# A change to a kernel

A Trainium2 kernel in raw Bass. Each change is traced through the code before it is run; then its result is given, and at the end why.

## The inputs

From the reference program:

~~~python
kernel_name = 'mk_flamingo_gated_d4_seqx_r4_7c7bfb'
~~~

The reference program's inputs, by name, type and shape:

~~~text
x: float32 [4, 512, 256]
ctx_1024: float32 [4, 1024, 256]
mask_BxSxS2_bf1: bool [4, 512, 1024]
g_xattn: float32 [4]
g_ffn: float32 [4]
L0_xattn_wq: float32 [256, 256]
L0_xattn_bq: float32 [256]
L0_xattn_wk: float32 [256, 256]
L0_xattn_bk: float32 [256]
L0_xattn_wv: float32 [256, 256]
L0_xattn_bv: float32 [256]
L0_xattn_wo: float32 [256, 256]
L0_xattn_bo: float32 [256]
L0_ffn_w1: float32 [1024, 256]
L0_ffn_b1: float32 [1024]
L0_ffn_w2: float32 [256, 1024]
L0_ffn_b2: float32 [256]
L1_xattn_Wq: float32 [16, 256, 16]
L1_xattn_bq: float32 [16, 16]
L1_xattn_Wk: float32 [16, 256, 16]
L1_xattn_bk: float32 [16, 16]
L1_xattn_Wv: float32 [16, 256, 16]
L1_xattn_bv: float32 [16, 16]
L1_xattn_Wo: float32 [256, 256]
L1_xattn_bo: float32 [256]
L1_ffn_kernel: bfloat16 [256, 256]
L1_ffn_input_scale: float32 [1]
L1_ffn_kernel_scale: float32 [1]
L1_ffn_bias: bfloat16 [256]
L2_xattn_W: float32 [256, 256]
L2_xattn_b: float32 [256]
L2_ffn_W_r: float32 [256, 256]
L2_ffn_W_k: float32 [256, 256]
L2_ffn_W_v: float32 [256, 256]
L2_ffn_mu_r: float32 [256]
L2_ffn_mu_k: float32 [256]
L3_xattn_Wq: float32 [256, 256]
L3_xattn_bq: float32 [256]
L3_xattn_Wk: float32 [256, 256]
L3_xattn_bk: float32 [256]
L3_xattn_Wv: float32 [256, 256]
L3_xattn_bv: float32 [256]
L3_xattn_Wo: float32 [256, 256]
L3_xattn_bo: float32 [256]
L3_ffn_Wqkv: float32 [6, 256, 3072]
L3_ffn_q_scale: float32 [6, 64]
L3_ffn_k_scale: float32 [6, 64]
L3_ffn_Wo: float32 [6, 1024, 256]
L3_ffn_ln_g: float32 [6, 256]
L3_ffn_ln_b: float32 [6, 256]
L3_ffn_W1: float32 [6, 256, 1364]
L3_ffn_b1: float32 [6, 1364]
L3_ffn_W2: float32 [6, 682, 256]
L3_ffn_b2: float32 [6, 256]
~~~

## The kernel

This version passes the check below. Parts that the changes do not touch are left out, as marked.

~~~python
from contextlib import ExitStack
import numpy as np
import concourse.bass as bass
from concourse import mybir
ALU = mybir.AluOpType
ACT = mybir.ActivationFunctionType
AX = mybir.AxisListType
F32 = mybir.dt.float32
F32R = mybir.dt.float32r
BF16 = mybir.dt.bfloat16
FP8 = mybir.dt.float8e4
U8 = mybir.dt.uint8
I32 = mybir.dt.int32
P = 128
B, S, S2, D = 4, 512, 1024, 256
C = D // P
H = 16
HD = D // H
QT = S // P
KT = S2 // P
G4 = H // 4
FF0 = 1024 // P
PAD = 8
ROW = PAD + S
EPS = 1e-5
MASKED = -1e30
PIECE = S // 4
PAIRS = [(0, 0), (0, 1), (0, 2), (1, 0), (1, 1), (2, 0)]
STACK = len(PAIRS) * HD
DEPTH, LHD, WIN = 6, 64, 64
INNER = H * LHD
HID = int(D * 4 * 2 / 3)
HT = -(-HID // P)
VECS = {}
_n = 0
for _name, _w in (
    [("L0_bq", 2), ("L0_bk", 2), ("L0_bo", 2), ("L0_b1", FF0), ("L0_b2", 2),
     ("L1_bq", 2), ("L1_bk", 2), ("L1_bo", 2), ("L2_b", 2), ("mu_r", 2), ("mu_k", 2),
     ("L3_bq", 2), ("L3_bk", 2), ("L3_bo", 2), ("g_x", 4), ("g_f", 4), ("s_in", 1), ("s_k", 1)]
# ... lines 40 to 44 left out
N_VECS = _n
def bc(ap, axis, n):
    dims = [list(d) for d in ap.ap]
    return bass.AP(ap.tensor, ap.offset, dims[:axis] + [[0, n]] + dims[axis:])
class Order:
    def __init__(self, parts):
        self.parts, self.count, self.nth, self.place, self.now = list(parts), {}, {}, {}, 0
        for i, (stage, u) in enumerate(self.parts):
            assert (stage, u) not in self.nth, (stage, u)
            self.count[stage] = self.count.get(stage, 0) + 1
            self.nth[stage, u] = self.count[stage]
            self.place[stage, u] = i
    def walk(self):
        for self.now, (stage, u) in enumerate(self.parts):
            yield stage, u
    def at(self, stage, u):
        assert self.place[stage, u] <= self.now, (stage, u, self.parts[self.now])
        return self.nth[stage, u]
def plan(order, slots, opens, closes):
    free, held, got, turns = [(s, None) for s in slots], {}, {}, {}
    for p in order.parts:
        for key in opens(p):
            slot, before = free.pop(0)
            turns[slot] = turns.get(slot, 0) + 1
            got[key] = (slot, before, turns[slot])
            held[key] = slot
        for key, signal in closes(p):
            free.append((held.pop(key), (signal, order.nth[p])))
    assert not held, held
    return got
class Waiting:
    def __init__(self, engine):
        self.engine, self.met = engine, {}
    def wait_ge(self, sem, value):
        if self.met.get(sem.name, 0) < value:
            self.engine.wait_ge(sem, value)
            self.met[sem.name] = value
class Steps:
    def __init__(self, waits, sem):
        self.waits, self.sem, self.n = waits, sem, 0
    def __call__(self, instruction):
        self.n += 1
        instruction.then_inc(self.sem, 1)
    def join(self):
        self.waits.wait_ge(self.sem, self.n)
LAG = 20
UNITS = [(L, b) for L in (0, 1, 3) for b in range(B)]
GROUPS = [(L, b, g) for L, b in UNITS for g in range(G4)]
CHUNKS = [(0, 0, 512, C), (0, 512, 512, C), (1, 0, D, FF0)]
def first_order():
    turn = {}
    def put(t, *parts):
        turn.setdefault(t, []).extend(parts)
    for n in range(len(GROUPS)):
        u = GROUPS[n]
        put(16 * n - 12 if n > 2 else -1, ("st", u))
    for n, (L, b) in enumerate(UNITS):
        for i in range(64):
            g, h, qt = i // 16, i % 16 // 4, i % 4
            put(64 * n + i, ("M", (L, b, g, h, qt)))
            put(64 * n + i + LAG, ("E", (L, b, g, h, qt)))
        for g in range(G4):
            t = 64 * n + 16 * g
            if L == 1:
                put(t + 16, ("sha", (L, b, g)))
            put(t + 17, ("sh", (L, b, g)))
            for k in range(KT // 2):
                put(t + LAG + 4 * k + 5, ("PV", (L, b, g, k)))
            put(t + LAG + 19, ("T", (L, b, g)))
            for i in range(QT):
                put(t + LAG + 20 + i, ("R", (L, b, g, i)))
        for k in range(KT // 2):
            put(64 * n + LAG - 10 + 4 * k if n else -1, ("va", (L, b, k)))
        put(64 * n + LAG + 73, ("wo", (L, b, 0)))
        put(64 * n + LAG + 75, ("wo", (L, b, 1)))
        if L == 1:
            put(64 * n - 16, ("ml", (b, 0)), ("ml", (b, 1)))
            for i in range(4):
                put(64 * n - 4 + i, ("mc", (b, i)), ("ml", (b, i + 2)))
                put(64 * n + 7 + LAG + 4 * i - 20, ("mc", (b, 4 + i)), *([("ml", (b, 6 + i))] if i < 2 else []))
    def norm(L, b):
        return [[("ln1", (L, b))], [], [("ln2", (L, b))], [("ln3", (L, b))]]
    def project(L, b):
        u = (L, b)
        out = [[("cx", u)]] + norm(L, b)
        for j in range(7):
            out.append([("pj", (L, b, j))] * (j < 6) + [("pk", (L, b, j - 1))] * (j > 0))
        return out
    def forward0(b):
        return (norm("f0", b) + [[("f0a", (b, i)), ("f0a", (b, i + 1))] for i in range(0, FF0, 2)]
                + [[]] + [[("f0b", (b, m))] for m in range(C)])
    def forward1(b):
        return norm("f1", b) + [[("q1", (b, c))] for c in range(C)] + [[]] + [[("m1", (b, m))] for m in range(C)]
    def single(b):
        out = [[("xl", b)]] + norm("x2", b) + [[("ep", (b, m, n))] for m in range(C) for n in range(3)]
        out += [[("s2", (b, 0))], [], [("s3", (b, 0))]]
        for qt in range(QT):
            out += [[("t2", (b, qt))]]
            if qt + 1 < QT:
                out += [[("s2", (b, qt + 1))]]
            out += [[("v2", (b, qt))]]
            if qt + 1 < QT:
                out += [[("s3", (b, qt + 1))]]
        return out
    def forward2(b):
        return (norm("f2", b) + [[("mx", b)]] + [[("k2", (b, m))] for m in range(C)] + [[]]
                + [[(s, (b, m))] for m in range(C) for s in ("r2", "r3")])
    def last_norm(b):
        return [[("kp", b)]] + norm("n", b) + [[("cp", b)]]
    def middle(b):
        return forward1(b) + single(b) + forward2(b)
    loads = {2: [("wl", "L1_o")], 5: [("wl", "L2_ff"), ("wl", "L2_att"), ("qw", 0)], 6: [("wl", "L3_o")]}
    fill = {0: [[("bz", c)] for c in range(3)], 2: forward0(0), 3: forward0(1), 4: forward0(2), 5: forward0(3),
            6: middle(0), 7: middle(1), 8: middle(2), 9: middle(3), 10: last_norm(0), 11: last_norm(1)}
    put(-3, ("wl", "L0_att"), ("wl", "L0_o"), ("wl", "L0_ff"))
    turns = [(-3, x) for x in project(0, 0)]
    for n in range(len(UNITS)):
        if n + 1 < len(UNITS):
            t0 = 64 * n + LAG + 3
            L, b = UNITS[n + 1]
            if b == 0:
# ... lines 166 to 169 left out
        turns.append((64 * n + 63, loads.get(n, [])))
    turns += [(64 * 12 + LAG + 20, x) for b in (2, 3) for x in last_norm(b)]
    for t, x in turns:
        put(t, *x)
    return Order(p for t in sorted(turn) for p in turn[t])
def first_part(nc, a, at, s):
    tensor, vector, scalar, gpsimd, sync = nc.tensor, nc.vector, nc.scalar, nc.gpsimd, nc.sync
    PE, V, A, G, SP = at.PE, at.V, at.A, at.G, at.SP
    X, gates, vec, sm, psum, tokens = at.X, at.gates, at.vec, at.sm, at.psum, at.tokens
    ident, ident_b, ones_mean = at.ident, at.ident_b, at.ones_mean
    order = first_order()
    S_ = {name: s(name) for name in (
        "ln1_pe ln1_dve ln1_act ln2_pe ln2_dve ln2_pool ln3_pe ln3_dve half_set pj_pe pj_f pj_act pj_pool pk_act pk_pool va_pe va_dve mc_dve M_pe M_dve sha_dve "
        "sh_pe sh_dve E_pe E_act PV_pe T_act R_dve T_pool wo_pe wo_act wo_dve bz_abs bz_pe bz_mean bz_sign bz_dve bz_end "
        "f0a_pe f0a_act f0b_pe f0b_act f0b_dve qw_dve q1_dve m1_pe m1_dve ep_pe ep_act s2_pe s2_dve s2_act s3_dve t2_pe t2_act "
        "v2_pe v2_dve mx_dve k2_pe k2_dve k2_act r2_pe r2_dve r2_act r3_pe r3_dve cp_dve "
        "att_in wo_in ff_in l2ff_in l2att_in k8_in bias_in cx_in cx2_in ctok_in").split()}
    at.over = S_["cp_dve"]
    parts_out = [s(f"parts_out{i}") for i in range(3)]
    stack_in = [s(f"stack_in{i}") for i in range(3)]
    shift_in = [s(f"shift_in{i}") for i in range(4)]
    kept = [s(f"kept{b}") for b in range(B)]
    mask_in = [s(f"mask_in{i}") for i in range(2)]
    step = at.step
    with ExitStack() as p1:
        def psb(name, shape, dt=F32):
            return p1.enter_context(nc.sbuf_tensor(name, shape, dt))
        w_att = psb("w_att", [P, 7 * D])
        w_o = psb("w_o", [P, 2, G4 * D])
# ... lines 199 to 204 left out
        work = psb("work", [P, 3, S])
        parts = psb("parts", [P, 3, 3, S], BF16)
        stacks = [psb(f"stack{i}", [P, 3 * S2]) for i in range(3)]
        values = psb("values", [P, KT, H, 32])
        probs = psb("probs", [P, 6, 2, S])
        outs = psb("attn", [P, G4, S])
        maxes = psb("maxes", [P, 4, 48])
        shifts = psb("shifts", [16, 4, 2, P], BF16)
        masks_q = psb("mask_by_query", [P, QT * S2], BF16)
        masks_k = psb("mask_by_key", [P, KT * S], BF16)
        mask_u8 = psb("mask_u8", [P, 2, S2], U8)
        sums = psb("sums", [P, S])
        stat2 = psb("stat2", [P, 4])
        ln_stats = psb("ln_stats1", [P, 2, QT])
        minus_half = psb("minus_half1", [P, QT])
        added = psb("added", [P, S])
        q_dram = {u: nc.dram_tensor(f"q_parts{u[0]}{u[1]}", [D, 3, S], BF16).ap() for u in UNITS}
        k_dram = {u: nc.dram_tensor(f"k_parts{u[0]}{u[1]}", [D, 3, S2], BF16).ap() for u in UNITS}
        w_ff = arena[:, 0:4096]
        hidden = arena[:, 4096:8192].rearrange("p (k n) -> p k n", k=FF0)
        w3 = arena[:, 0:6 * D].rearrange("p (w c n) -> p w c n", w=3, c=C)
        eo = arena[:, 1536:3584].rearrange("p (c n) -> p c n", c=C)
        ex = arena[:, 3584:4608].rearrange("p (c n) -> p c n", c=C)
        ctok = arena[:, 4608:6656].rearrange("p (t n) -> p t n", t=KT)
        pr2 = arena[:, 6656:7680].rearrange("p (k n) -> p k n", k=2)
        pt2 = arena[:, 7680:8704].rearrange("p (k n) -> p k n", k=2)
        cx2 = arena[:, 6656:8704].rearrange("p (c n) -> p c n", c=C)
        mixed = arena[:, 1536:3584].rearrange("p (k n) -> p k n", k=4)
        kact = arena[:, 3584:4608].rearrange("p (k n) -> p k n", k=2)
        qwork = [arena[:, 4608 + i * S:4608 + (i + 1) * S] for i in range(4)]
        xq = arena[:, 6656:7424].bitcast(BF16).rearrange("p (c n) -> p c n", c=3)
# ... lines 236 to 239 left out
        wo = {L: w_o[:, i, :].rearrange("p (g n) -> p g n", g=G4) for L, i in ((0, 0), (1, 1), (3, 0))}
# ... lines 241 to 243 left out
        CLOSES = {"ln1": "ln1_dve", "ln2": "ln2_dve", "ln3": "ln3_dve", "pj": "pj_f", "va": "va_dve", "sh": "sh_dve", "wo": "wo_act", "bz": "bz_mean",
                  "f0a": "f0a_act", "f0b": "f0b_act", "m1": "m1_dve", "ep": "ep_act", "v2": "v2_dve", "k2": "k2_dve", "r2": "r2_dve",
                  "r3": "r3_dve"}
        PAIRED = {"M": "M_dve", "E": "E_act", "s2": "s2_act", "t2": "t2_act"}
        def leaves(p, table):
            return [(p, table[p[0]])] if p[0] in table else []
        def takes(p, table):
            return [p] if p[0] in table else []
        def work_opens(p):
            stage, u = p
            names = {"ln1": [("ln", u, i) for i in range(2)], "pj": [("f", u)], "bz": [("bz", u, i) for i in range(2)], "r2": [("sg", u)]}
            return names.get(stage, [])
        def work_closes(p):
            stage, u = p
            names = {"ln2": [(("ln", u, i), "ln2_pe") for i in range(2)], "pk": [(("f", u), "pk_pool")],
                     "bz": [(("bz", u, i), "bz_end") for i in range(2)], "r3": [(("sg", u), "r3_dve")]}
            return names.get(stage, [])
        one = plan(order, (6, 7),
                   lambda p: takes(p, CLOSES) + ([("acc", p[1][:3])] if p[0] == "PV" and p[1][3] == 0 else []),
                   lambda p: leaves(p, CLOSES) + ([(("acc", p[1]), "T_act")] if p[0] == "T" else []))
        two = plan(order, (0, 2, 4), lambda p: takes(p, PAIRED), lambda p: leaves(p, PAIRED))
        works = plan(order, range(3), work_opens, work_closes)
        def bank(key):
            return psum[:, one[key][0], :]
        def pair(key):
            return psum[:, two[key][0]:two[key][0] + 2, :]
        def buf(key):
            return work[:, works[key][0], :]
        def left(got, key, waits):
            before = got[key][1]
            if before:
                waits.wait_ge(S_[before[0]], before[1])
        at_ = order.at
        norms = [u for stage, u in order.parts if stage == "ln1"]
        def norm_left(L, b):
            if L in (0, 1, 3):
                return "pj_pe", "pj", (L, b, 1)
            return {"f0": ("f0a_pe", "f0a", (b, FF0 - 1)), "f1": ("q1_dve", "q1", (b, 1)), "x2": ("ep_pe", "ep", (b, 1, 2)),
                    "f2": ("mx_dve", "mx", b), "n": ("cp_dve", "cp", b)}[L]
        def x_after(L, b):
            return {0: None, "f0": ("wo_dve", "wo", (0, b, 1)), 1: ("f0b_dve", "f0b", (b, 1)), "f1": ("wo_dve", "wo", (1, b, 1)),
                    "x2": ("m1_dve", "m1", (b, 1)), "f2": ("v2_dve", "v2", (b, QT - 1)), 3: ("r3_dve", "r3", (b, 1)),
                    "n": ("wo_dve", "wo", (3, b, 1))}[L]
        JOBS = [("q", 0, 0), ("q", 1, 0), ("k", 0, 0), ("k", 0, 1), ("k", 1, 0), ("k", 1, 1)]
        group_of = {u: n for n, u in enumerate(GROUPS)}
        unit_of = {u: n for n, u in enumerate(UNITS)}
        STACK_DMAS = 16 * (2 * len(PAIRS) + 1)
        tile_of = lambda u: at_("E", u) - 1
        def ctx_tokens(n, of=cx):
            return [of[:, c, n * S:(n + 1) * S] for c in range(C)]
        def tensor_program():
            for stage, u in order.walk():
# ... lines 296 to 343 left out
                elif stage == "M":
                    L, b, g, h, qt = u
                    n = group_of[L, b, g]
                    PE.wait_ge(stack_in[n % 3], STACK_DMAS * (n // 3 + 1))
                    left(two, ("M", u), PE)
# ... lines 349 to 353 left out
                elif stage == "sh":
                    n = group_of[u]
                    if u[0] == 1:
                        PE.wait_ge(S_["sha_dve"], at_("sha", u))
# ... lines 358 to 361 left out
                elif stage == "E":
                    L, b, g, k2, h = u
                    n = group_of[L, b, g]
                    PE.wait_ge(shift_in[n % 4], 32 * (n // 4 + 1))
                    if L == 1:
# ... lines 367 to 381 left out
                    if k2 == 0:
                        left(one, acc, PE)
                    for i in range(2):
                        for h in range(4):
                            kt = 2 * k2 + i
                            pr = probs[:, tile_of((L, b, g, k2, h)) % 6, i, :]
                            ins = tensor.matmul(bank(acc)[32 * h:32 * h + 32, :], values[:, kt, 4 * g + h, :], pr,
                                                start=kt == 0, stop=kt == KT - 1)
                    ins.then_inc(S_["PV_pe"], 1)
                elif stage == "wo":
                    L, b, m = u
                    PE.wait_ge(S_["wo_in"], 16 * (1 + (0, 1, 3).index(L)))
                    PE.wait_ge(S_["T_pool"], at_("R", (L, b, 3, 3)) // QT)
                    left(one, ("wo", u), PE)
                    for g in range(G4):
                        ins = tensor.matmul(bank(("wo", u)), wo[L][:, g, m * P:(m + 1) * P], outs[:, g, :], start=g == 0, stop=g == G4 - 1)
                    ins.then_inc(S_["wo_pe"], 1)
                elif stage == "bz":
                    half, n0, n, nc_ = CHUNKS[u]
                    left(one, ("bz", u), PE)
                    for c in range(nc_):
                        PE.wait_ge(S_["bz_abs"], BZ[u] + c + 1)
                        tensor.matmul(bank(("bz", u))[:, 0:n], ones_mean[:, :], buf(("bz", u, 0))[:, 0:n],
                                      start=c == 0, stop=c == nc_ - 1).then_inc(S_["bz_pe"], 1)
                elif stage == "f0a":
# ... lines 407 to 509 left out
        def vector_program():
# ... lines 511 to 515 left out
            for stage, u in order.walk():
# ... lines 517 to 545 left out
                elif stage == "mc":
                    b, i = u
                    j = at_("mc", u) - 1
                    V.wait_ge(mask_in[j % 2], 16 * (j // 2 + 1))
                    if b and i < 4:
                        V.wait_ge(S_["M_dve"], at_("M", (1, b - 1, 3, 3, i)))
                    elif b:
# ... lines 553 to 556 left out
                elif stage == "M":
                    L, b, g, h, qt = u
                    n = group_of[L, b, g]
                    V.wait_ge(S_["M_pe"], at_("M", u))
                    if n > 3:
# ... lines 562 to 572 left out
                elif stage == "sha":
                    mx = maxes[:, group_of[u] % 4, :]
                    V.wait_ge(S_["M_dve"], at_("M", u + (3, 3)))
                    step(vector.tensor_scalar(mx[:, 16:32], mx[:, 0:16], 0.5 * MASKED, None, ALU.is_gt))
                    step.join()
                    step(vector.reciprocal(mx[:, 16:32], mx[:, 16:32]))
                    step.join()
                    step(vector.tensor_tensor(mx[:, 32:48], mx[:, 16:32], mx[:, 16:32], ALU.subtract))
                    step.join()
                    vector.tensor_tensor(mx[:, 0:16], mx[:, 0:16], mx[:, 32:48], ALU.add).then_inc(S_["sha_dve"], 1)
                elif stage == "sh":
                    n = group_of[u]
                    if n > 3:
                        V.wait_ge(shift_in[n % 4], 32 * (n // 4))
                    V.wait_ge(S_["sh_pe"], at_("sh", u))
                    ps = bank(("sh", u))[0:16, 0:P]
                    step(vector.tensor_scalar(shifts[:, n % 4, 0, :], ps, -1.0, None, ALU.mult))
                    step.join()
                    vector.scalar_tensor_tensor(out=shifts[:, n % 4, 1, :], in0=ps, scalar=-1.0, in1=shifts[:, n % 4, 0, :],
                                                op0=ALU.mult, op1=ALU.subtract).then_inc(S_["sh_dve"], 1)
                elif stage == "T":
                    L, b, g = u
                    V.wait_ge(S_["T_act"], at_("T", u))
                    if group_of[u]:
                        V.wait_ge(S_["T_pool"], group_of[u])
                    step(vector.stream_shuffle(sums[:, :], outs[:, g, :], [16 + i % 16 for i in range(32)]))
                elif stage == "R":
                    L, b, g, i = u
                    piece = sums[:, i * PIECE:(i + 1) * PIECE]
                    if i == 0:
                        step.join()
                    ins = vector.reciprocal(piece, piece)
                    if i == QT - 1:
                        ins.then_inc(S_["R_dve"], 1)
                elif stage == "wo":
                    L, b, m = u
                    V.wait_ge(S_["wo_act"], at_("wo", u))
                    vector.tensor_tensor(tokens(b, m), tokens(b, m), added[:, :], ALU.add).then_inc(S_["wo_dve"], 1)
                elif stage == "bz":
                    half, n0, n, nc_ = CHUNKS[u]
                    w = (w1, w2)[half]
                    ab, sg = buf(("bz", u, 0))[:, 0:n], buf(("bz", u, 1))[:, 0:n]
                    V.wait_ge(S_["bz_mean"], u + 1)
                    for c in range(nc_):
                        V.wait_ge(S_["bz_sign"], BZ[u] + c + 1)
                        step(vector.tensor_tensor(sg, sg, ab, ALU.mult))
                        step.join()
                        step(vector.tensor_tensor(sg, sg, w[:, c, n0:n0 + n], ALU.subtract))
                        step.join()
                        ins = vector.tensor_tensor(w[:, c, n0:n0 + n], w[:, c, n0:n0 + n], sg, ALU.add)
                        if c < nc_ - 1:
# ... lines 624 to 635 left out
                elif stage == "q1":
# ... lines 637 to 643 left out
                    step(vector.tensor_copy(xq[:, 2, :], xn[:, c, PAD:ROW]))
                    step.join()
                    quantize(xq[:, 2, :], xq[:, c, :], sm("inv_in"), qwork).then_inc(S_["q1_dve"], 1)
                elif stage == "m1":
# ... lines 648 to 651 left out
                    step(vector.tensor_scalar(yq[:, 0:S], bank(("m1", u)), sm("s_both"), None, ALU.mult))
                    step.join()
                    step(vector.tensor_scalar(yq[:, S:2 * S], yq[:, 0:S], bias_b[:, m:m + 1], None, ALU.add))
                    step.join()
                    vector.scalar_tensor_tensor(out=tokens(b, m), in0=yq[:, S:2 * S], scalar=gates[:, 5:6], in1=tokens(b, m),
                                                op0=ALU.mult, op1=ALU.add).then_inc(S_["m1_dve"], 1)
# ... lines 658 to 718 left out
        def scalar_program():
            for stage, u in order.walk():
# ... lines 721 to 750 left out
                elif stage == "T":
# ... lines 752 to 754 left out
                    if n > 3:
                        A.wait_ge(S_["wo_pe"], at_("wo", UNITS[n // 4 - 1] + (1,)))
                    scalar.activation(outs[:, g, :], bank(("acc", (L, b, g))), ACT.Copy).then_inc(S_["T_act"], 1)
                elif stage == "wo":
                    L, b, m = u
# ... lines 760 to 819 left out
        def added_left(waits):
            i = order.now
            for st, u in reversed(order.parts[:i]):
                if st in ("wo", "f0b"):
                    waits.wait_ge(S_[st + "_dve"], at_(st, u))
                    break
        def gpsimd_program():
            G.wait_ge(S_["half_set"], 1)
            for stage, u in order.walk():
                if stage == "ln2":
                    G.wait_ge(S_["ln2_dve"], at_("ln2", u))
                    gpsimd.tensor_tensor(ln_stats[:, 1, :], ln_stats[:, 0, :], minus_half[:, :], ALU.pow).then_inc(S_["ln2_pool"], 1)
                if stage == "pj":
                    i = at_("pj", u) - 1
                    f = buf(("f", u))
                    G.wait_ge(S_["pj_act"], at_("pj", u))
                    gpsimd.tensor_tensor(f, f, parts[:, i % 3, 0, :], ALU.subtract).then_inc(S_["pj_pool"], 1)
                elif stage == "pk":
                    i = at_("pj", u) - 1
                    G.wait_ge(S_["pk_act"], at_("pk", u))
                    gpsimd.tensor_tensor(parts[:, i % 3, 2, :], buf(("f", u)), parts[:, i % 3, 1, :],
                                         ALU.subtract).then_inc(S_["pk_pool"], 1)
                elif stage == "R" and u[3] == QT - 1:
                    L, b, g, i = u
                    n = group_of[L, b, g]
                    G.wait_ge(S_["R_dve"], n + 1)
                    gpsimd.tensor_tensor(outs[:, g, :], outs[:, g, :], sums[:, :], ALU.mult).then_inc(S_["T_pool"], 1)
        def sync_program():
            sync.dma_start(bias_b[:, :], a["L1f_bias"]).then_inc(S_["bias_in"], 16)
            sync.dma_start(w_ffb[:, :, :], a["L1f_w"]).then_inc(S_["k8_in"], 16)
            for stage, u in order.walk():
                if stage == "wl":
                    if u in ("L0_att", "L1_att", "L3_att"):
                        L = int(u[1])
                        if L:
                            done = (0, 3) if L == 1 else (1, 3)
                            SP.wait_ge(S_["pj_pe"], at_("pj", done + (5,)))
                            SP.wait_ge(S_["va_pe"], at_("va", done + (3,)))
                            SP.wait_ge(S_["va_dve"], at_("va", done + (3,)))
                        sync.dma_start(w_att[:, 0:6 * D], a[u][:, 0:6 * D]).then_inc(S_["att_in"], 16)
                        sync.dma_start(w_att[:, 6 * D:7 * D], a["bv"][:, (0, 1, None, 2)[L], :]).then_inc(S_["att_in"], 16)
                    elif u in ("L0_o", "L1_o", "L3_o"):
                        L = int(u[1])
                        if L == 3:
                            SP.wait_ge(S_["wo_pe"], at_("wo", (0, 3, 1)))
                        sync.dma_start(w_o[:, int(L == 1), :], a[f"L{L}_att"][:, 6 * D:10 * D]).then_inc(S_["wo_in"], 16)
                    elif u == "L0_ff":
                        sync.dma_start(w_ff, a[u]).then_inc(S_["ff_in"], 16)
                    elif u == "L2_ff":
                        SP.wait_ge(S_["f0b_pe"], 2 * B)
                        sync.dma_start(arena[:, 0:6 * D], a[u]).then_inc(S_["l2ff_in"], 16)
                    else:
                        sync.dma_start(l2_att[:, :], a[u]).then_inc(S_["l2att_in"], 16)
                elif stage == "cx":
                    b, n = u[1], unit_of[u]
                    if n:
                        SP.wait_ge(S_["va_pe"], at_("va", UNITS[n - 1] + (3,)))
                    for c in range(C):
                        sync.dma_start(cx[:, c, :], a["ctxT"][c * P:(c + 1) * P, b, :]).then_inc(S_["cx_in"], 16)
                elif stage == "pk":
# ... lines 880 to 882 left out
                    dram = (q_dram if kind == "q" else k_dram)[L, b]
                    SP.wait_ge(S_["pk_pool"], at_("pk", u))
                    sync.dma_start(dram[m * P:(m + 1) * P, :, n * S:(n + 1) * S], parts[:, i % 3, :, :]).then_inc(parts_out[i % 3], 16)
                elif stage == "st":
                    L, b, g = u
                    n = group_of[u]
                    for j in range(6):
                        i = at_("pj", (L, b, j)) - 1
                        SP.wait_ge(parts_out[i % 3], 16 * (i // 3 + 1))
                    if n > 2:
                        SP.wait_ge(S_["E_pe"], at_("E", GROUPS[n - 3] + (3, 3)))
                    k, q = kst[n % 3], qst[n % 3]
                    rows = slice(g * 4 * HD, (g + 1) * 4 * HD)
                    for i, (pq, pk) in enumerate(PAIRS):
                        sync.dma_start(q[i * HD:(i + 1) * HD, :, :], q_dram[L, b][rows, pq, :].rearrange(
                            "(h d) n -> d h n", d=HD)).then_inc(stack_in[n % 3], 16)
                        sync.dma_start(k[i * HD:(i + 1) * HD, :, :], k_dram[L, b][rows, pk, :].rearrange(
                            "(h d) n -> d h n", d=HD)).then_inc(stack_in[n % 3], 16)
                    sync.dma_start(k[STACK:STACK + 2, :, :], a["ones"].rearrange("r (h n) -> r h n", h=4)).then_inc(stack_in[n % 3], 16)
                elif stage == "sh":
                    n = group_of[u]
                    SP.wait_ge(S_["sh_dve"], at_("sh", u))
                    for i in range(2):
                        dst = qst[n % 3][STACK + i:STACK + i + 1, :, :].rearrange("r h (t q) -> r (h t) q", q=P)
                        sync.dma_start(dst, shifts[:, n % 4, i, :]).then_inc(shift_in[n % 4], 16)
                elif stage == "ml":
                    b, i = u
                    j = at_("ml", u) - 1
                    if j > 1:
                        SP.wait_ge(S_["mc_dve"], j - 1)
                    if i < 4:
                        src, dst = a["mask"][b, i * P:(i + 1) * P, :], mask_u8[:, j % 2, :]
                    else:
                        src = a["maskT"][b, 2 * (i - 4) * P:(2 * (i - 4) + 2) * P, :].rearrange("(t p) q -> p t q", p=P)
                        dst = mask_u8[:, j % 2, :].rearrange("p (t q) -> p t q", t=2)
                    sync.dma_start(dst, src).then_inc(mask_in[j % 2], 16)
                elif stage == "xl":
                    b = u
                    if b:
                        SP.wait_ge(S_["v2_pe"], at_("v2", (b - 1, QT - 1)))
                    SP.wait_ge(S_["q1_dve"], at_("q1", (b, 1)))
                    SP.wait_ge(S_["m1_dve"], at_("m1", (b, 1)))
                    for c in range(C):
                        sync.dma_start(cx2[:, c, :], a["ctxT"][c * P:(c + 1) * P, b, :]).then_inc(S_["cx2_in"], 16)
                    sync.dma_start(ctok, a["ctx"][b].rearrange("(t p) n -> p t n", p=P)).then_inc(S_["ctok_in"], 16)
                elif stage == "kp":
                    b = u
                    SP.wait_ge(S_["wo_dve"], at_("wo", (3, b, 1)))
                    for c in range(C):
                        sync.dma_start(at.x_kept[c * P:(c + 1) * P, b, :], tokens(b, c)).then_inc(kept[b], 16)
        BZ = [sum(CHUNKS[i][3] for i in range(n)) for n in range(len(CHUNKS))]
# ... lines 934 to 938 left out
QW = C * 3 * 4 * LHD
FW = C * 2 * HT * P + HT * D
COLS = 3 * 4 * LHD
STAGED = 512
HALF = LHD // 2
def weights_of(d, g, b):
    return d, 1 if b >= B // 2 and g < 2 else 0, g
def last_order():
    turn = {}
    def put(t, *parts):
        turn.setdefault(t, []).extend(parts)
    def load(t, step, name, chunks):
        for n, j in enumerate(chunks):
            put(t + n * step, ("lq", name + (j,)))
    units = [(d, g if h == 0 else 3 - g, 2 * h + b) for d in range(DEPTH) for h in range(2) for g in range(4) for b in range(2)]
    groups = list(dict.fromkeys(weights_of(*u) for u in units))
# ... lines 955 to 966 left out
        for stage, lag in (("qkv", 0), ("rot", 1), ("tr", 3), ("sc", 4), ("ex", 4), ("pt", 5), ("pv", 6), ("ot", 7)):
# ... lines 968 to 983 left out
def last_part(nc, a, at, s):
    tensor, vector, scalar, gpsimd, sync = nc.tensor, nc.vector, nc.scalar, nc.gpsimd, nc.sync
    PE, V, A, G, SP = at.PE, at.V, at.A, at.G, at.SP
# ... lines 987 to 989 left out
    S_ = {name: s(name) for name in (
# ... lines 991 to 995 left out
    step = at.step
    with ExitStack() as p2:
        def psb(name, shape, dt=F32):
            return p2.enter_context(nc.sbuf_tensor(name, shape, dt))
# ... lines 1000 to 1021 left out
        ONE = {"qkv": 2, "tr": 1, "pt": 1, "pv": 1, "ot": 1, "wo": 2, "fa": 1, "fb": 1, "fy": 1, "fh": 2, "fw": 1}
        LEAVES = {"qkv": ("qkv_dve", "qkv_act"), "tr": ("tr_act",), "pt": ("pt_act",), "pv": ("pv_dve",), "ot": ("ot_dve",), "wo": ("add_dve", "add_dve"),
                  "fa": ("fa_dve",), "fb": ("fb_dve",), "fy": ("fy_dve",)}
        ELSEWHERE = {"fh": [("fh", 0, "fh_act")], "fg": [("fh", 1, "fg_dve")], "fx": [("fw", 0, "fx_dve")]}
        def rest(stage, u):
            return stage in ("fh", "fg") and u[2] == HT - 1
        def banks_taken(p):
            return [p + (i,) for i in range(ONE.get(p[0], 0)) if i or not rest(*p)]
        def banks_left(p):
            return ([(p + (i,), sem) for i, sem in enumerate(LEAVES.get(p[0], ()))]
                    + [((st, p[1], i), sem) for st, i, sem in ELSEWHERE.get(p[0], []) if i or not rest(*p)])
        one = plan(order, (2, 3, 4, 5, 6, 7), banks_taken, banks_left)
        two = plan(order, (0,), lambda p: [p[1]] if p[0] == "sc" else [], lambda p: [(p[1], "ex_act")] if p[0] == "ex" else [])
        def use(slots, opens, closes):
            return plan(order, range(slots),
                        lambda p: [(k, p[1][:n]) for st, n, end, ks in opens if p[0] == st and p[1][n:] in end for k in ks],
                        lambda p: [((k, p[1][:n]), sem) for st, n, end, ks, sem in closes if p[0] == st and p[1][n:] in end for k in ks])
# ... lines 1039 to 1059 left out
        at_ = order.at
        def left(got, key, waits):
            before = got[key][1]
            if before:
                waits.wait_ge(S_[before[0]], before[1])
        def bank(key):
            return psum[:, one[key][0], :]
        def buf(*key):
            return work[:, work_at[key][0], :]
        def stat(name, u):
            return stats[:, stat_at[name, u][0], :]
        def loaded(key, j):
            return at_("lq", key + (j,))
        def chunk(u):
            kind, j = u[0], u[-1]
            if kind == "f":
                to = [w[:, j * STAGED:(j + 1) * STAGED] for w in (w12_hi, w12_lo)]
                return a["w12"][u[1]][:, j * STAGED:(j + 1) * STAGED], to
            src = a["quads"][u[1], u[3]]
            if kind == "q":
                to = [w[:, wqkv_at[u[1:4]][0], j * STAGED:(j + 1) * STAGED] for w in (wqkv_hi, wqkv_lo)]
                return src[:, j * STAGED:(j + 1) * STAGED], to
            return src[:, QW:QW + 2 * D], [w[:, wout_at[u[1:4]][0], :] for w in (wout_hi, wout_lo)]
        def three(ps, wh, wl, xh, xl, first, last, moving_weights=False):
            pairs = [(xh, wh), (xh, wl), (xl, wh)] if moving_weights else [(wh, xh), (wh, xl), (wl, xh)]
            for n, (l, r) in enumerate(pairs):
                ins = tensor.matmul(ps, l, r, start=first and n == 0, stop=last and n == 2)
            return ins
        def rows(i):
            return min(P, HID - i * P)
        def tok(tt):
            return slice(tt * P, (tt + 1) * P)
# ... lines 1092 to 1094 left out
        def scores(u):
            b0 = two[u][0]
            return psum[:, b0:b0 + 2, 0:2 * P].rearrange("p e (j n) -> p e j n", j=2)
        def soft(u):
            return small_stats[:, soft_at["soft", u][0], :]
        def window_keys(n, e, pair, w):
            even, odd = (w // 2, 4 + w // 2) if w % 2 == 0 else (w // 2, 5 + w // 2)
            part = keys[64 * e:64 * e + 64, n, pair, even * WIN:(even + 1) * WIN]
            dims = [list(d) for d in part.ap]
            return bass.AP(part.tensor, part.offset, [dims[0], [(odd - even) * WIN, 2], [1, WIN]])
        def with_one(ap, lo=0, hi=P):
            return ap[lo:hi, :, 0:LHD]
        def tensor_program():
# ... lines 1108 to 1302 left out
                        ins = vector.tensor_tensor(tokens(b, m), bank(("wo", u, m)), tokens(b, m), ALU.add)
# ... lines 1304 to 1427 left out
        def gpsimd_program():
            pool_step = Steps(G, at.pool_step)
            G.wait_ge(S_["zeroed"], 1)
            for stage, u in order.walk():
# ... lines 1432 to 1441 left out
                elif stage == "rot":
# ... lines 1443 to 1450 left out
                    k = t1[:, 4 * LHD:8 * LHD].rearrange("p (h d) -> p h d", h=4)
                    gpsimd.tensor_tensor(k, k, bc(st[:, 12:16], 2, LHD), ALU.mult).then_inc(S_["rot_pool"], 1)
                elif stage == "fa":
                    G.wait_ge(S_["fa_act"], at_("fa", u))
# ... lines 1455 to 1464 left out
        def sync_program():
            sync.dma_start(band[:, :, :, :], a["band"]).then_inc(S_["band_in"], 16)
            for stage, u in order.walk():
                if stage == "lq":
                    slot = stage_at["lq", u][0]
                    left(stage_at, ("lq", u), SP)
                    sync.dma_start(staged[:, slot, :], chunk(u)[0]).then_inc(staged_in[slot], 16)
                elif stage == "rt":
                    if u:
                        SP.wait_ge(S_["rt_dve"], u)
                    if u > 1:
                        SP.wait_ge(S_["qkv_dve"], at_("qkv", (u - 2, 0, B - 1, QT - 1)))
                    sync.dma_start(rotary[:, u % 2], a["rotary"]).then_inc(S_["rt_in"], 16)
                    sync.dma_start(scales[:, :, :], a["qk_scale"][u]).then_inc(S_["rt_in"], 16)
# ... lines 1479 to 1485 left out
def build(nc, a, out):
    ctx = ExitStack()
    with ctx:
        def s(name):
            return ctx.enter_context(nc.semaphore(name))
        def sb(name, shape, dt=F32):
            return ctx.enter_context(nc.sbuf_tensor(name, shape, dt))
        tensor, vector, scalar, gpsimd, sync = nc.tensor, nc.vector, nc.scalar, nc.gpsimd, nc.sync
        at = Shared()
        at.PE, at.V, at.A, at.G, at.SP = (Waiting(e) for e in (tensor, vector, scalar, gpsimd, sync))
        PE, V, A, G, SP = at.PE, at.V, at.A, at.G, at.SP
        at.vector_step, at.pool_step = s("vector_step"), s("pool_step")
        psum = ctx.enter_context(nc.psum_tensor("psum", [P, 8, 512], F32))
        X = sb("x_resid", [P, C, B, ROW])
# ... lines 1500 to 1505 left out
        x_kept = nc.dram_tensor("x_kept", [D, B, S], F32).ap()
        small_at, used = {}, [0]
        def vec(name, i=0):
            return vecs[:, VECS[name] + i:VECS[name] + i + 1]
        def vec2(name):
            return vecs[:, VECS[name]:VECS[name] + 2]
        def new(name, width):
            small_at[name] = used[0]
            used[0] += width
            return small[:, used[0] - width:used[0]]
        def sm(name, i=0):
            return small[:, small_at[name] + i:small_at[name] + i + 1]
        def tokens(b, c, shift=0):
            return X[:, c, b, PAD - shift:ROW - shift]
# ... lines 1520 to 1531 left out
        for L, gi in (("L0", 0), ("L1", 1), ("L3", 3)):
# ... lines 1533 to 1542 left out
        step = Steps(V, at.vector_step)
        at.X, at.gates, at.vec, at.sm, at.psum, at.tokens, at.step = X, gates, vec, sm, psum, tokens, step
# ... lines 1545 to 1552 left out
        with nc.sbuf_tensor("x_back", [P, C, B, S], F32) as back:
            SP.wait_ge(done, order.nth["fx", (DEPTH - 1, B - 1, C - 1)])
            for b in range(B):
                for c in range(C):
                    sync.dma_start(back[:, c, b, :], x_kept[c * P:(c + 1) * P, b, :]).then_inc(back_in[b], 16)
            for b in range(B):
# ... lines 1559 to 1563 left out
                ins.then_inc(final, 1)
                SP.wait_ge(final, b + 1)
                for c in range(C):
                    sync.dma_start(out[c * P:(c + 1) * P, b, :], back[:, c, b, :]).then_inc(out_written, 16)
            sync.wait_ge(out_written, 16 * C * B)
def _layout(x):
    n = x.shape[0] // P
    return np.ascontiguousarray(x.reshape(n, P, -1).transpose(1, 0, 2).reshape(P, -1))
def lay_out(i):
# ... lines 1573 to 1582 left out
    def att(L, wq, wk, wv, wo):
        wop = np.zeros((H, 32, D), np.float32)
        wop[:, :HD] = wo.reshape(H, HD, D)
        a[L] = np.ascontiguousarray(np.concatenate([_layout(wq), _layout(wk), _layout(wv), _layout(wop.reshape(H * 32, D))], 1))
# ... lines 1587 to 1602 left out
    for L in ("L0", "L1", "L3"):
# ... lines 1604 to 1633 left out
    a["band"] = np.ascontiguousarray(np.tile(tiles.transpose(2, 0, 1, 3), (2, 1, 1, 1))).astype(bf16)
# ... lines 1635 to 1637 left out
    wo = i["L3_ffn_Wo"].reshape(DEPTH, 4, 4 * LHD, D)
# ... lines 1639 to 1649 left out
def kernel(**inputs):
    import concourse.bacc as _bacc
    from concourse.bass_utils import run_bass_kernel_spmd as _run
    nc = _bacc.Bacc("TRN2", target_bir_lowering=False, num_devices=1)
    arrays = {f"in_{k}": v for k, v in lay_out(inputs).items()}
    aps = {k[3:]: nc.dram_tensor(k, v.shape, mybir.dt.from_np(v.dtype), kind="ExternalInput").ap() for k, v in arrays.items()}
    out = nc.dram_tensor("out_xT", (D, B, S), F32, kind="ExternalOutput").ap()
    build(nc, aps, out)
    r = _run(nc, [arrays], core_ids=[0])
    return np.ascontiguousarray(r.results[0]["out_xT"].transpose(1, 2, 0))
~~~

## The check

Each version is built for the chip and then run in the instruction-level simulator with its race detector on. The run must end, and the outputs must be finite and agree with the reference within bounds. A version can fail by a data race, a semaphore race, a deadlock, NaN or inf, wrong values, a read of memory that it has not written, or a refusal by the build. The simulator fills memory that was never written with NaN and refuses most reads of bytes that still belong to an earlier tile. The race detector takes semaphore waits and drains, with what follows from them, as order. Queue order serves between TensorE's matmuls and transposes, except in the row-tile case below; on another engine it does not order a compute instruction's write after an earlier compute instruction's read, whatever the distance. It also counts as data races, when nothing orders them, two engines on one PSUM bank and 32-partition quadrant, reads included; two matmuls from different row tiles of one tiling mode into one bank and quadrant; and two Pool instructions in which different Q7 cores both read or both write the same 16 partitions, the cores being counted from each operand's start partition. A wait on an engine's compute instruction covers its earlier compute instructions. Most reads of SBUF or PSUM bytes last written under another tensor's name are refused, padding included.

## Change 1, to the kernel above

~~~diff
--- before.py
+++ after.py
@@ -110,13 +110,17 @@
             put(t + 17, ("sh", (L, b, g)))
             for k in range(KT // 2):
                 put(t + LAG + 4 * k + 5, ("PV", (L, b, g, k)))
-            put(t + LAG + 19, ("T", (L, b, g)))
-            for i in range(QT):
-                put(t + LAG + 20 + i, ("R", (L, b, g, i)))
+            put(t + LAG + 18, ("T", (L, b, g)))
+            put(t + LAG + 18, ("Ta", (L, b, g)))
+            put(t + LAG + 20, ("Tb", (L, b, g)))
+            put(t + LAG + 21, ("R", (L, b, g)))
+            put(t + LAG + 21, ("Rc", (L, b, g)))
+            put(t + LAG + 23, ("Rd", (L, b, g)))
+            put(t + LAG + 24, ("Rp", (L, b, g)))
         for k in range(KT // 2):
             put(64 * n + LAG - 10 + 4 * k if n else -1, ("va", (L, b, k)))
-        put(64 * n + LAG + 73, ("wo", (L, b, 0)))
-        put(64 * n + LAG + 75, ("wo", (L, b, 1)))
+        put(64 * n + LAG + 74, ("wo", (L, b, 0)))
+        put(64 * n + LAG + 76, ("wo", (L, b, 1)))
         if L == 1:
             put(64 * n - 16, ("ml", (b, 0)), ("ml", (b, 1)))
             for i in range(4):
@@ -183,6 +187,7 @@
         "sh_pe sh_dve E_pe E_act PV_pe T_act R_dve T_pool wo_pe wo_act wo_dve bz_abs bz_pe bz_mean bz_sign bz_dve bz_end "
         "f0a_pe f0a_act f0b_pe f0b_act f0b_dve qw_dve q1_dve m1_pe m1_dve ep_pe ep_act s2_pe s2_dve s2_act s3_dve t2_pe t2_act "
         "v2_pe v2_dve mx_dve k2_pe k2_dve k2_act r2_pe r2_dve r2_act r3_pe r3_dve cp_dve "
+        "sums_moved scales_moved "
         "att_in wo_in ff_in l2ff_in l2att_in k8_in bias_in cx_in cx2_in ctok_in").split()}
     at.over = S_["cp_dve"]
     parts_out = [s(f"parts_out{i}") for i in range(3)]
@@ -214,12 +219,15 @@
         masks_k = psb("mask_by_key", [P, KT * S], BF16)
         mask_u8 = psb("mask_u8", [P, 2, S2], U8)
         sums = psb("sums", [P, S])
+        few_sums = psb("few_sums", [P, 2, HD])
         stat2 = psb("stat2", [P, 4])
         ln_stats = psb("ln_stats1", [P, 2, QT])
         minus_half = psb("minus_half1", [P, QT])
         added = psb("added", [P, S])
         q_dram = {u: nc.dram_tensor(f"q_parts{u[0]}{u[1]}", [D, 3, S], BF16).ap() for u in UNITS}
         k_dram = {u: nc.dram_tensor(f"k_parts{u[0]}{u[1]}", [D, 3, S2], BF16).ap() for u in UNITS}
+        sums_dram = [nc.dram_tensor(f"sums_of_heads{i}", [4, S], F32).ap() for i in range(2)]
+        scales_dram = [nc.dram_tensor(f"scales_of_heads{i}", [4, S], F32).ap() for i in range(2)]
         w_ff = arena[:, 0:4096]
         hidden = arena[:, 4096:8192].rearrange("p (k n) -> p k n", k=FF0)
         w3 = arena[:, 0:6 * D].rearrange("p (w c n) -> p w c n", w=3, c=C)
@@ -391,7 +399,7 @@
                 elif stage == "wo":
                     L, b, m = u
                     PE.wait_ge(S_["wo_in"], 16 * (1 + (0, 1, 3).index(L)))
-                    PE.wait_ge(S_["T_pool"], at_("R", (L, b, 3, 3)) // QT)
+                    PE.wait_ge(S_["T_pool"], at_("Rp", (L, b, 3)))
                     left(one, ("wo", u), PE)
                     for g in range(G4):
                         ins = tensor.matmul(bank(("wo", u)), wo[L][:, g, m * P:(m + 1) * P], outs[:, g, :], start=g == 0, stop=g == G4 - 1)
@@ -590,20 +598,10 @@
                     step.join()
                     vector.scalar_tensor_tensor(out=shifts[:, n % 4, 1, :], in0=ps, scalar=-1.0, in1=shifts[:, n % 4, 0, :],
                                                 op0=ALU.mult, op1=ALU.subtract).then_inc(S_["sh_dve"], 1)
-                elif stage == "T":
-                    L, b, g = u
-                    V.wait_ge(S_["T_act"], at_("T", u))
-                    if group_of[u]:
-                        V.wait_ge(S_["T_pool"], group_of[u])
-                    step(vector.stream_shuffle(sums[:, :], outs[:, g, :], [16 + i % 16 for i in range(32)]))
                 elif stage == "R":
-                    L, b, g, i = u
-                    piece = sums[:, i * PIECE:(i + 1) * PIECE]
-                    if i == 0:
-                        step.join()
-                    ins = vector.reciprocal(piece, piece)
-                    if i == QT - 1:
-                        ins.then_inc(S_["R_dve"], 1)
+                    sm_ = few_sums[:, group_of[u] % 2, :]
+                    V.wait_ge(S_["sums_moved"], 32 * at_("Tb", u))
+                    vector.reciprocal(sm_, sm_).then_inc(S_["R_dve"], 1)
                 elif stage == "wo":
                     L, b, m = u
                     V.wait_ge(S_["wo_act"], at_("wo", u))
@@ -839,10 +837,9 @@
                     G.wait_ge(S_["pk_act"], at_("pk", u))
                     gpsimd.tensor_tensor(parts[:, i % 3, 2, :], buf(("f", u)), parts[:, i % 3, 1, :],
                                          ALU.subtract).then_inc(S_["pk_pool"], 1)
-                elif stage == "R" and u[3] == QT - 1:
-                    L, b, g, i = u
-                    n = group_of[L, b, g]
-                    G.wait_ge(S_["R_dve"], n + 1)
+                elif stage == "Rp":
+                    L, b, g = u
+                    G.wait_ge(S_["scales_moved"], 32 * at_("Rd", u))
                     gpsimd.tensor_tensor(outs[:, g, :], outs[:, g, :], sums[:, :], ALU.mult).then_inc(S_["T_pool"], 1)
         def sync_program():
             sync.dma_start(bias_b[:, :], a["L1f_bias"]).then_inc(S_["bias_in"], 16)
@@ -905,6 +902,24 @@
                     for i in range(2):
                         dst = qst[n % 3][STACK + i:STACK + i + 1, :, :].rearrange("r h (t q) -> r (h t) q", q=P)
                         sync.dma_start(dst, shifts[:, n % 4, i, :]).then_inc(shift_in[n % 4], 16)
+                elif stage == "Ta":
+                    n = group_of[u]
+                    SP.wait_ge(S_["T_act"], at_("T", u))
+                    sync.dma_start(sums_dram[n % 2], outs[HD:P:2 * HD, u[2], :]).then_inc(S_["sums_moved"], 16)
+                elif stage == "Tb":
+                    n = group_of[u]
+                    SP.wait_ge(S_["sums_moved"], 32 * at_("Ta", u) - 16)
+                    sync.dma_start(few_sums[:, n % 2, :], sums_dram[n % 2].rearrange("h (a c) -> (h a) c", c=HD)).then_inc(S_["sums_moved"], 16)
+                elif stage == "Rc":
+                    n = group_of[u]
+                    SP.wait_ge(S_["R_dve"], at_("R", u))
+                    sync.dma_start(scales_dram[n % 2].rearrange("h (a c) -> (h a) c", c=HD), few_sums[:, n % 2, :]).then_inc(S_["scales_moved"], 16)
+                elif stage == "Rd":
+                    n = group_of[u]
+                    SP.wait_ge(S_["scales_moved"], 32 * at_("Rc", u) - 16)
+                    if n:
+                        SP.wait_ge(S_["T_pool"], n)
+                    sync.dma_start(sums[:, :], bc(scales_dram[n % 2], 1, 2 * HD)).then_inc(S_["scales_moved"], 16)
                 elif stage == "ml":
                     b, i = u
                     j = at_("ml", u) - 1
~~~

### Trace

1. The hunks in order.
 - `first_order`: `T` moves to t+LAG+18. New stages are `Ta` (+18), `Tb` (+20), `Rc` (+21), `Rd` (+23) and `Rp` (+24), with `R` at +21. `R` now has one part per group, and `wo` moves to 74 and 76.
 - Two semaphores, `sums_moved` and `scales_moved`.
 - Buffers: `few_sums` [128,2,16], and two DRAM slots each of `sums_dram` and `scales_dram`, [4,512].
 - PE `wo`: waits for `T_pool` by the count of `Rp`.
 - DVE: the `T` shuffle goes; `R` becomes one reciprocal on `few_sums`.
 - Pool: the multiply moves to `Rp`, behind `scales_moved`.
 - SP: four DMA stages.

2. Do shapes and bytes agree? `outs[HD:P:2 * HD, u[2], :]` selects partitions 16, 48, 80 and 112, so [4,512]. The removed shuffle read rows 16 to 31 of each 32-partition head as sums, so row 16 holds one. `(h a) c` with c=16 gives 4·32=128 rows of 16, matching `few_sums[:, n % 2, :]`. `bc(scales_dram, 1, 32)` gives dims [512,4],[0,32],[1,512], which is 128·512 elements for `sums`. The repeat is on the source, which the Trainium skill's DMA page allows. The shapes (4,32,512) and (128,512) differ in rank. The passing `sh` DMA pairs (1,16,128) with (16,128), which shows only that a unit dim is tolerated; the builder's treatment of the split dim is not printed. `few_sums` grows each partition by 128 bytes. All its bytes are written by `Tb` under its own name before `R`.

3. Can the order or bank plan break? In group t, `PV` ends at t+37, `T` is at t+38, `Ta` follows it at t+38, `Tb` is at t+40, `R` then `Rc` at t+41, `Rd` at t+43 and `Rp` at t+44. For g=3, `Rp` is at 48+44=92 and `wo` at 94. Every `at_` in the printed lines refers to an earlier part or to the current one. The accumulator bank frees one turn earlier, so the two slots cannot run out for this reason. Each new wait names a producer earlier in the common order, so no cycle appears.

4. Is `sums_moved` sound with two DMAs per group on one semaphore? For n=0, `Ta` brings 16, `Tb` waits for 32·1−16=16, and `R` waits for 32. `Ta(1)` comes after `Rc(0)` in SP's program. `Rc(0)` waits for `R_dve` ≥ 1, and that reciprocal waited for 32. So `Tb(0)` has landed in full before `Ta(1)` can add anything. For n=20 the values are 656 for `Tb` and 672 for `R`; for n=47 they are 1520 and 1536, under the same chain. This counter is closed by `SP.wait_ge(S_["R_dve"], at_("R", u))`.

5. Are buffers reused safely, given properly met counters? `few_sums` slot 0: `Tb(2)` follows `Rd(0)`, which waited for `Rc(0)` to finish. `sums_dram` slot 0: `Ta(2)` follows `R(0)`, which waited for `Tb(0)`. `sums`: `Rd(n)` waits for `T_pool` ≥ n, so the multiply of group n−1 is done. `outs`: `Rp(n)` writes after the chain `Ta`, `Tb`, `R`, `Rc`, `Rd`, so `Ta`'s read is over. The old `T_pool` wait that went with the shuffle is replaced at `Rd`, not at any earlier stage.

6. Is `scales_moved` sound in the same way? For n=0: `Rc(0)` gives 16. `Rd(0)` waits for 16 and is issued, to give 32. Pool's `G.wait_ge(S_["scales_moved"], 32 * at_("Rd", u))` asks for 32. SP does not wait for 32. Its next DMA on this semaphore is `Rc(1)`, behind `R_dve` ≥ 2. That reciprocal needs `sums_moved` ≥ 64, hence `Ta(1)`, hence `T_act` of group 1. None of these names `T_pool`, `scales_moved` or `Rp(0)`. `T_pool` ≥ 1 is asked only by `Rd(1)`, after `Rc(1)` is out. So by these waits alone `Rc(1)` can be in flight beside `Rd(0)`, and 16+16 from the two `Rc` transfers can meet the wait for 32.

7. Could some other SP or DVE wait order `Rc(n+1)` after `Rd(n)`? A later Pool instruction could do it: `pk_pool` or `ln2_pool` signalled after `Rp(n)`, and waited for before `Rc(n+1)`. During projection such parts are frequent, and the spacing lines are left out. The last unit settles the matter. `fill[11]` is `last_norm(1)`, there is no next unit to project, and only its one `ln2` runs on Pool. `last_norm(2)` and `last_norm(3)` start at 64·12+40=808. In that unit `Rp(44)` is at 748 and `Rc(45)` at 761, `Rp(45)` at 764 and `Rc(46)` at 777, `Rp(46)` at 780 and `Rc(47)` at 793. One `ln2` can bridge at most one of these three gaps. The `wo` parts of unit 10 lie at 734 and 736, before `Rp(44)`, and wait for groups up to 43 only. The visible ACT `T` wait reaches back to the previous unit's `wo_pe`, which is no help inside a unit. ACT lines 752 to 754 are unseen.

8. Does DMA queue order rescue it? Both transfers issue from SP. The Trainium skill's DMA page states that completion is not FIFO per issuing engine, and that two DMAs in flight on one semaphore let an early completion of the later one fill the count of the earlier. That is this pattern: for n=45, the wait for 32·46=1472 can be met by `Rc(46)` in place of `Rd(45)`. Pool would then read `sums` while `Rd(45)` writes it, so a data race is the consequence.

9. Remaining places. The DVE reciprocal takes fp32 SBUF in place, which is legal, and its input is ordered by a DMA semaphore. Pool's multiply uses SBUF operands on the same partitions. `Rd(n+1)`'s own wait, 32(n+1)−16 beyond `Rd(n)`, needs every increment issued so far, so it is unambiguous. `scales_dram` slot reuse rests on `T_pool`, and so inherits the doubt of step 6.

10. Weighing: shapes, banks and buffer rotation hold, apart from the builder's view of the broadcast shape. `sums_moved` closes through `R_dve`, while `scales_moved` has no such closure before the next `Rc`. The ambiguous wait arises by construction and ranks above the data race that follows from it. The forecast is a semaphore race on `scales_moved` between Pool's wait at `Rp(n)` and the increment of `Rc(n+1)`.

Verdict before the run: it fails with a semaphore race (chance of passing: 20 in 100).

### Result

The version failed with a semaphore race.

~~~text
SemaphoreRace: SP (I-15895) increments semaphore 174:scales_moved from 64 to 80 and is not ordered after Pool (I-15340)'s wait for it >= 64, which can be met by SP (I-15872) (incremented it to 64) and also by this update: on hardware the wait may pass after either.
~~~

## Trying a fix

Step 6 found it. SP I-15872 is `Rd(1)`, which brings `scales_moved` to 64; I-15895 is `Rc(2)`, 64 to 80; Pool I-15340 is the wait of `Rp(1)` for 32·2=64. `T_pool` must hold back `Rc`, so its wait moves there from `Rd`.

~~~diff
--- before.py
+++ after.py
@@ -914,10 +914,10 @@
                     n = group_of[u]
                     SP.wait_ge(S_["R_dve"], at_("R", u))
+                    if n:
+                        SP.wait_ge(S_["T_pool"], n)
                     sync.dma_start(scales_dram[n % 2].rearrange("h (a c) -> (h a) c", c=HD), few_sums[:, n % 2, :]).then_inc(S_["scales_moved"], 16)
                 elif stage == "Rd":
                     n = group_of[u]
                     SP.wait_ge(S_["scales_moved"], 32 * at_("Rc", u) - 16)
-                    if n:
-                        SP.wait_ge(S_["T_pool"], n)
                     sync.dma_start(sums[:, :], bc(scales_dram[n % 2], 1, 2 * HD)).then_inc(S_["scales_moved"], 16)
                 elif stage == "ml":
~~~

`T_pool` at n comes from `Rp(n-1)`, whose Pool wait then precedes `Rc(n)`. `Rd(n)` follows on SP, so `sums` stays protected. `Rp(n-1)` lies before `Rc(n)` in the order and needs only earlier parts, so no deadlock appears. No count or buffer changes. The race stopped the run at an early group, so a later fault could still show, but the traced reuse of buffers holds. Chance of passing: 88 in 100.

The patched version passed the check.

The run confirms that no semaphore race or other reported fault is left; the patched version was not run on a chip. The patch cures the fault and gives up the overlap of `Rc(n)`'s DMA with `Rd(n-1)` and Pool's multiply of group n−1. The first try's "`T_pool` must hold back `Rc`" is too strong: separate semaphores for `Rc` and `Rd`, with the wait left at `Rd`, would also order the increments.

## Why change 1 failed

An increment that could meet a wait in place of one it counted must be ordered after that wait or after the increments it counted. `Rc(2)`'s was ordered neither after Pool's wait for 64 nor after `Rd(1)`'s increment, which that wait counted. Before the change `R_dve` rose once per group, and the next group's shuffle first waited for `T_pool`. On a chip Pool could multiply by `sums` that `Rd` is still writing; harm is possible there (not run).

The trace in hindsight. Step 6 decided it. Recounted: 656, 672, 1520, 1536 and 1472 hold, and so do the turns 748, 761, 764, 777, 780 and 793. Step 7 argued from the last unit, while the message reports the second group's wait and the third group's `Rc`. Step 6's own example, `Rc(1)` against the wait for 32, is not the pair reported; whether a `pk` part of the next unit ordered it rests on lines 166 to 169, which are left out. Step 8's data race in `sums` is a consequence, not reported. The patched version's pass settles step 2's doubt: the build takes the (4,32,512) source for `sums`. The message settles the unseen ACT lines of step 7 for the pair it reports: nothing there ordered it. Step 9 is false in two places. The wait of `Rd(n+1)` is for 32(n+2)−16, which is 16 beyond the 32(n+1) that `Rd(n)` completes; it does need every increment issued so far. For that reason the reuse of `scales_dram` does not inherit the doubt of step 6: `Rc(n+2)` follows `Rd(n+1)` on SP, whose own wait already needs `Rd(n)` to have landed.

To carry over. Where two DMAs per round increment one semaphore and a third engine waits for the round's total, check that the next round's first increment is ordered after that engine's wait, or after all the increments of the round that the wait counts. A wait of some other engine serves only if it gives one of these orders.
